# A change to a kernel

A Trainium2 kernel in raw Bass. Each change is traced through the code before it is run; then its result is given, and at the end why.

## The inputs

The reference program's inputs, by name, type and shape:

~~~text
dense_ctx: float32 [1024, 16]
ids: int32 [1024, 39]
tbl_0: float32 [1000, 16]
tbl_1: float32 [1250, 16]
tbl_2: float32 [1250, 16]
tbl_3: float32 [125000, 16]
tbl_4: float32 [12500, 16]
tbl_5: float32 [1000, 16]
tbl_6: float32 [125000, 16]
tbl_7: float32 [1250, 16]
tbl_8: float32 [125000, 16]
tbl_9: float32 [1000, 16]
tbl_10: float32 [12500, 16]
tbl_11: float32 [12500, 16]
tbl_12: float32 [125000, 16]
tbl_13: float32 [1000, 16]
tbl_14: float32 [125000, 16]
tbl_15: float32 [1250, 16]
tbl_16: float32 [12500, 16]
tbl_17: float32 [1000, 16]
tbl_18: float32 [1250, 16]
tbl_19: float32 [1000, 16]
tbl_20: float32 [1250, 16]
tbl_21: float32 [1000, 16]
tbl_22: float32 [125000, 16]
tbl_23: float32 [125000, 16]
tbl_24: float32 [1250, 16]
tbl_25: float32 [12500, 16]
tbl_26: float32 [1250, 16]
tbl_27: float32 [1000, 16]
tbl_28: float32 [1250, 16]
tbl_29: float32 [1000, 16]
tbl_30: float32 [1000, 16]
tbl_31: float32 [125000, 16]
tbl_32: float32 [1000, 16]
tbl_33: float32 [125000, 16]
tbl_34: float32 [1250, 16]
tbl_35: float32 [125000, 16]
tbl_36: float32 [12500, 16]
tbl_37: float32 [125000, 16]
tbl_38: float32 [1000, 16]
W_top1: float32 [272, 512]
b_top1: float32 [512]
W_top2: float32 [512, 256]
b_top2: float32 [256]
W_top3: float32 [256, 1]
L0_rec_w0: float32 [39, 39, 128]
L0_rec_w1: float32 [39, 64, 128]
L0_rec_w2: float32 [39, 64, 128]
L0_rec_b0: float32 [128]
L0_rec_b1: float32 [128]
L0_rec_b2: float32 [128]
~~~

## The kernel

This version passes the check below.

~~~python
from contextlib import ExitStack
import concourse.bass as bass
from concourse import mybir
F32 = mybir.dt.float32
F32R = mybir.dt.float32r
I32 = mybir.dt.int32
ALU = mybir.AluOpType
ACT = mybir.ActivationFunctionType
AX_X = mybir.AxisListType.X
P = 128
FIELDS = 39
DIM = 16
SHIFTS = FIELDS // 2 + 1
SPC = P // FIELDS
ROWS0 = SPC * FIELDS
CHUNKS0 = -(-SHIFTS // SPC)
XROWS = FIELDS + CHUNKS0 * SPC - 1
UNITS = 128
HALF = UNITS // 2
CHUNKS = (FIELDS + 1) // 2
N = 512
DPT = N // P
TPB = DIM // DPT
PAIRS = CHUNKS // 2
PAIRS0 = -(-CHUNKS0 // 2)
KINDS = {1: "PVPUPVPPVP", 0: "UUUU", 2: "UUPVPUVPVP"}
ORDER = (1, 0, 2)
WHOLE_SLOTS = 6
SPLIT_SLOTS = 4
DEFER = 2
LOADS = 5
CPL = CHUNKS // LOADS
TWICE = 2
AHEAD = 2
class Tile:
    def __init__(self, first, turn=None):
        self.first, self.turn = first, turn
    def plus(self, n):
        return Tile(self.first + n, self.turn)
    def count(self, each, offset=0):
        fixed = each * self.first + offset
        return fixed if self.turn is None else self.turn * (each * TPB) + fixed
    def blocks(self, each=1, offset=0):
        fixed = each * (self.first // TPB) + offset
        return fixed if self.turn is None else self.turn * each + fixed
    def visits(self, ring, each=1, offset=0):
        fixed = each * (self.first // ring) + offset
        return fixed if self.turn is None else self.turn * (each * TPB // ring) + fixed
def wait(eng, semaphore, value):
    if not isinstance(value, int) or value > 0:
        eng.wait_ge(semaphore, value)
def build_kernel(nc, dense_ctx, ids, tables, W_top1, b_top1, W_top2, b_top2, W_top3,
                 w0, w1, w2, b0, b1, b2, y):
    B = ids.shape[0]
    BLOCKS = B // P
    TILES = BLOCKS * TPB
    CTX = dense_ctx.shape[1]
    T1 = W_top1.shape[1]
    T2 = W_top2.shape[1]
    M1, M2 = T1 // P, T2 // P
    LOOP0 = AHEAD
    TURNS = (TILES - 2 * AHEAD) // TPB
    WEIGHT_LOADS = 11
    x_rows = nc.dram_tensor("x_rows", (TILES, XROWS, N), F32, kind="Internal").ap()
    w0_k = nc.dram_tensor("w0_k", (FIELDS, XROWS, UNITS), F32, kind="Internal").ap()
    w0_h = nc.dram_tensor("w0_h", (XROWS, FIELDS, UNITS), F32, kind="Internal").ap()
    with ExitStack() as ctx:
        def sb(name, shape, dt=F32):
            return ctx.enter_context(nc.sbuf_tensor(name, shape, dt))
        def bank(name):
            return ctx.enter_context(nc.psum_tensor(name, [P, N], F32))
        def sem(name):
            return ctx.enter_context(nc.semaphore(name))
        ident = sb("ident", [P, P])
        w0s = sb("w0s", [P, CHUNKS0, UNITS])
        split_chunks = [(layer, 2 * j + i) for layer in (1, 2) for j in range(PAIRS)
                        for i in range(2) if KINDS[layer][j] != "U"]
        whole_chunks = [(layer, 2 * j + i) for layer in (1, 2) for j in range(PAIRS)
                        for i in range(2) if KINDS[layer][j] == "U"]
        w_whole = sb("w_whole", [P, len(whole_chunks), UNITS])
        w_head = sb("w_head", [P, len(split_chunks), UNITS], F32R)
        w_rest = sb("w_rest", [P, len(split_chunks), UNITS], F32R)
        bias = sb("bias", [P, 3])
        bias_t1 = sb("bias_t1", [P, M1])
        bias_t2 = sb("bias_t2", [P, M2])
        wt3 = sb("wt3", [P, M2])
        ctx_rows = sb("ctx_rows", [P, BLOCKS, CTX])
        idx_all = sb("idx_all", [P, BLOCKS, FIELDS], I32)
        idx = sb("idx", [P, FIELDS], I32)
        gathered = sb("gathered", [P, FIELDS, DIM])
        emb = sb("emb", [P, SPC, FIELDS * DIM])
        xt = sb("xt", [FIELDS, 2, N])
        x_shift = sb("x_shift", [ROWS0, CHUNKS0, N])
        x_rep = sb("x_rep", [P, LOADS + TWICE, CPL, N])
        whole = sb("whole", [P, WHOLE_SLOTS, 2, N])
        head = sb("head", [P, SPLIT_SLOTS, 2, N], F32R)
        rest = sb("rest", [P, SPLIT_SLOTS, 2, N], F32R)
        w0a, w0b = (whole[:, slot].rearrange("p a n -> p (a n)")[:, 0:CHUNKS0 * UNITS]
                    .rearrange("p (c s) -> p c s", s=UNITS) for slot in range(2))
        direct = sb("direct", [P, 2, TPB, N])
        direct01, direct2 = direct[:, 0], direct[:, 1]
        w_loaded = {layer: place.rearrange("p c n -> p (c n)")[:, 0:CHUNKS * UNITS]
                    .rearrange("p (c s) -> p c s", s=UNITS)
                    for layer, place in ((1, x_rep[:, LOADS:].rearrange("p g c n -> p (g c) n")),
                                         (2, direct[:].rearrange("p a t n -> p (a t) n")))}
        flat = x_rep[:].rearrange("p g c n -> p (g c n)")
        at = [0]
        def in_x_rep(rows, size):
            at[0] += size
            return flat[0:rows, at[0] - size:at[0]]
        wt1 = in_x_rep(P, 2 * T1).rearrange("p (c m) -> p c m", c=2)
        wt1c = in_x_rep(CTX, T1)
        wt2 = in_x_rep(P, M1 * T2).rearrange("p (c m) -> p c m", c=M1)
        assert at[0] <= TWICE * CPL * N
        h1 = in_x_rep(P, M1 * B).rearrange("p (m n) -> p m n", m=M1)
        h2 = in_x_rep(P, M2 * B).rearrange("p (m n) -> p m n", m=M2)
        ctx_t = in_x_rep(CTX, B)
        y_row = in_x_rep(1, B)
        sum01 = sb("sum01", [P, B])
        sum2 = sb("sum2", [P, B])
        z = [bank("z_even"), bank("z_odd")]
        x0_bank = [bank("x0_even"), bank("x0_odd")]
        x1_bank = bank("x1_bank")
        x2_bank = bank("x2_bank")
        whole_psum = ctx.enter_context(nc.psum_tensor("whole_psum", [P, 2, N], F32))
        mlp = [whole_psum[:, 0, :], whole_psum[:, 1, :]]
        s_w0_ext = sem("w0_extended")
        s_w0_load = sem("w0_loaded")
        s_w0_zero = sem("w0_zeroed")
        s_w0 = sem("w0_ready")
        s_w12_zero = sem("w12_zeroed")
        s_w = sem("weights_loaded")
        s_ident0 = sem("ident_zeroed")
        s_ident = sem("ident_ready")
        s_ids = sem("ids_loaded")
        s_idx = sem("idx_ready")
        s_gather = sem("gather_landed")
        s_emb = sem("emb_ready")
        s_x0 = sem("x0_transposed")
        s_xt = sem("xt_ready")
        s_stored = sem("x_rows_stored")
        s_shift = sem("x_shift_loaded")
        s_rep = [sem(f"x_rep_loaded_{g}") for g in range(LOADS + TWICE)]
        s_prod = sem("products_made")
        s_head = sem("heads_made")
        s_rest_p = sem("rests_made_by_pool")
        s_rest_v = sem("rests_made_by_vector")
        s_used = sem("products_used")
        s_split_h = sem("weight_heads_made")
        s_split = sem("weights_split")
        s_wt = sem("top_weights_loaded")
        s_x1 = sem("x1_ready")
        s_x2 = sem("x2_ready")
        s_d01 = sem("direct01_ready")
        s_d2 = sem("direct2_ready")
        s_sum01 = sem("sum01_ready")
        s_sum2 = sem("sum2_ready")
        s_ctx_t = sem("ctx_transposed")
        s_ctx = sem("ctx_ready")
        s_mm = sem("mlp_bank_full")
        s_act = sem("mlp_bank_read")
        s_out = sem("y_stored")
        def before(t, layer, j, kinds="UPV"):
            def among(which, upto=None):
                return sum(kind in kinds for kind in KINDS[which][:upto])
            here = among(layer, j)
            if t.turn is None and t.first < 0:
                return here
            last = t.turn is None and t.first == TILES - 1
            for which in ORDER[:ORDER.index(layer)]:
                if not (which == 0 and last):
                    here += among(which)
            return t.count(sum(among(which) for which in ORDER), among(0) + here)
        def number(t, layer, j, kinds):
            return before(Tile(t.first), layer, j, kinds)
        def rep_place(t, g):
            return g + LOADS if g < TWICE and t.first % 2 else g
        def wait_rep(eng, t, g):
            eng.wait_ge(s_rep[rep_place(t, g)], t.visits(2, 32, 32) if g < TWICE else t.count(32, 32))
        run_order = [(step, layer, j) for step in range(-1, TILES) for layer in ORDER
                     if (step >= 0 or layer == 0) and (step < TILES - 1 or layer != 0)
                     for j in range(len(KINDS[layer]))]
        def earlier(t, layer, j, kinds, back):
            now = run_order.index((t.first, layer, j))
            found = [x for x in run_order[:now] if KINDS[x[1]][x[2]] in kinds]
            if len(found) < back:
                return None
            step, layer, j = found[-back]
            return Tile(step, t.turn), layer, j
        def kind_of(product):
            return KINDS[product[1]][product[2]]
        def wait_used(eng, product):
            eng.wait_ge(s_used, before(*product) + 1)
        def wait_rest(eng, product):
            kind = kind_of(product)
            eng.wait_ge(s_rest_p if kind == "P" else s_rest_v, before(*product, kind) + 1)
        def split_slot(product):
            return number(*product, "PV") % SPLIT_SLOTS
        def whole_slot(product):
            return whole[:, number(*product, "UP") % WHOLE_SLOTS]
        def stage(t, layer):
            if t.turn is None and t.first < 0:
                return 0
            last = t.turn is None and t.first == TILES - 1
            return t.count(3, {1: 1, 0: 2, 2: 3}[layer] - (1 if last and layer == 2 else 0))
        def z_of(t, layer):
            return z[stage(Tile(t.first), layer) % 2]
        def steps(eng, body, turns=TURNS):
            for t in range(-AHEAD, LOOP0):
                body(Tile(t))
            with eng.Fori(0, turns) as turn:
                for k in range(TPB):
                    body(Tile(LOOP0 + k, turn))
            for t in range(LOOP0 + turns * TPB, TILES):
                body(Tile(t))
        def has_layers12(t):
            return t.turn is not None or t.first >= 0
        def has_layer0(t):
            return t.turn is not None or -1 <= t.first < TILES - 1
        def has_transposes(t):
            return t.turn is not None or t.first < TILES - AHEAD
        block = ctx.enter_context(nc.Block())
        @block.sync
        def _(sp):
            sp.dma_start(idx_all[:], ids.rearrange("(b p) f -> p b f", p=P)).then_inc(s_ids, 16)
            sp.dma_start(w0_k[:, 0:FIELDS, :], w0).then_inc(s_w0_ext, 16)
            sp.dma_start(w0_k[:, FIELDS:, :], w0[:, 0:XROWS - FIELDS, :]).then_inc(s_w0_ext, 16)
            sp.dma_start(w0_h[0:FIELDS, :, :], w0).then_inc(s_w0_ext, 16)
            sp.dma_start(w0_h[FIELDS:, :, :], w0[0:XROWS - FIELDS, :, :]).then_inc(s_w0_ext, 16)
            sp.wait_ge(s_w0_ext, 64)
            sp.wait_ge(s_w0_zero, 2)
            kf = w0_k.rearrange("h k s -> (h k) s")
            hf = w0_h.rearrange("h k s -> (h k) s")
            for r in range(SPC):
                n = CHUNKS0 - (SPC * (CHUNKS0 - 1) + r >= SHIFTS)
                rows = slice(FIELDS * r, FIELDS * (r + 1))
                sp.dma_start(w0a[rows, 0:n, :], bass.AP(
                    tensor=kf.tensor, offset=r * UNITS,
                    ap=[[(XROWS + 1) * UNITS, FIELDS], [SPC * UNITS, n], [1, UNITS]])).then_inc(s_w0_load, 16)
                c0 = 1 if r == 0 else 0
                sp.dma_start(w0b[rows, c0:n, :], bass.AP(
                    tensor=hf.tensor, offset=(SPC * c0 + r) * FIELDS * UNITS,
                    ap=[[(FIELDS + 1) * UNITS, FIELDS], [SPC * FIELDS * UNITS, n - c0],
                        [1, UNITS]])).then_inc(s_w0_load, 16)
            whole_rows = (CHUNKS - 1) * P
            sp.wait_ge(s_w12_zero, 2)
            for layer, w in ((1, w1), (2, w2)):
                rows = w.rearrange("h k s -> (h k) s")
                sp.dma_start(w_loaded[layer][:, 0:CHUNKS - 1, :],
                             rows[0:whole_rows].rearrange("(c p) s -> p c s", p=P)).then_inc(s_w, 16)
                sp.dma_start(w_loaded[layer][0:HALF, CHUNKS - 1, :], rows[whole_rows:]).then_inc(s_w, 16)
            for n, b in enumerate((b0, b1, b2)):
                sp.dma_start(bias[:, n:n + 1], b.rearrange("(s a) -> s a", a=1)).then_inc(s_w, 16)
            sp.dma_start(bias_t1[:], b_top1.rearrange("(m p) -> p m", p=P),
                         allow_slow_non_contiguous=True).then_inc(s_w, 16)
            sp.dma_start(bias_t2[:], b_top2.rearrange("(m p) -> p m", p=P),
                         allow_slow_non_contiguous=True).then_inc(s_w, 16)
            sp.dma_start(wt3[:], W_top3.rearrange("(c p) a -> p (c a)", p=P),
                         allow_slow_non_contiguous=True).then_inc(s_w, 16)
            sp.dma_start(ctx_rows[:], dense_ctx.rearrange("(b p) c -> p b c", p=P)).then_inc(s_w, 16)
            def source(row, first, pattern):
                return bass.AP(tensor=row.tensor, offset=row.offset + first * N, ap=pattern)
            def load_rep(t, groups):
                nxt = t.plus(1)
                row = x_rows[nxt.count(1)] if nxt.turn is None else x_rows[bass.ds(nxt.count(1), 1)]
                for g in groups:
                    user = t.plus(-1) if g < TWICE else t
                    if user.turn is not None or user.first >= 0:
                        sp.wait_ge(s_prod, before(user, 2, (g + 1) * (CPL // 2)))
                    elif t.first == 0 and g == 0:
                        sp.wait_ge(s_split, 1)
                    for half in range(2):
                        src = source(row, 2 * CPL * g + half, [[0, HALF], [2 * N, CPL], [1, N]])
                        place = rep_place(nxt, g)
                        sp.dma_start(x_rep[HALF * half:HALF * (half + 1), place], src).then_inc(s_rep[place], 16)
            def body(t):
                if has_layer0(t):
                    load_rep(t, range(TWICE))
                if has_transposes(t):
                    nxt = t.plus(AHEAD)
                    row = x_rows[nxt.count(1)] if nxt.turn is None else x_rows[bass.ds(nxt.count(1), 1)]
                    wait(sp, s_xt, nxt.count(1, 1))
                    now = xt[:, nxt.first % 2, :]
                    sp.dma_start(source(row, 0, [[N, FIELDS], [1, N]]), now).then_inc(s_stored, 16)
                    if has_layer0(t):
                        sp.wait_ge(s_prod, before(t, 0, PAIRS0))
                    sp.dma_start(source(row, FIELDS, [[N, XROWS - FIELDS], [1, N]]),
                                 now[0:XROWS - FIELDS, :]).then_inc(s_stored, 16)
                    wait(sp, s_stored, nxt.count(32, 32))
                    for r in range(SPC):
                        src = source(row, r, [[N, FIELDS], [SPC * N, CHUNKS0], [1, N]])
                        sp.dma_start(x_shift[FIELDS * r:FIELDS * (r + 1), :, :], src).then_inc(s_shift, 16)
                if has_layer0(t):
                    load_rep(t, range(TWICE, LOADS))
            steps(sp, body)
            sp.wait_ge(s_prod, before(Tile(TILES - 2), 2, PAIRS))
            sp.dma_start(wt1, W_top1[0:2 * P].rearrange("(c p) m -> p c m", p=P)).then_inc(s_wt, 16)
            sp.dma_start(wt1c, W_top1[2 * P:]).then_inc(s_wt, 16)
            sp.dma_start(wt2, W_top2.rearrange("(c p) m -> p c m", p=P)).then_inc(s_wt, 16)
            sp.wait_ge(s_w0_load, 16 * 2 * SPC)
            sp.wait_ge(s_out, 16)
        @block.gpsimd
        def _(pool):
            def new_indices(b):
                src = idx_all[:, b, :] if isinstance(b, int) else idx_all[:, bass.ds(b, 1), :]
                nc.gpsimd.tensor_copy(idx[:], src).then_inc(s_idx, 1)
            def gather(f):
                nc.gpsimd.indirect_dma_start(
                    gathered[:, f, :], None, tables[f],
                    bass.IndirectOffsetOnAxis(ap=idx[:, f:f + 1], axis=0)).then_inc(s_gather, 16)
            def rests(t, layer, fields):
                for j in [j for j, kind in enumerate(KINDS[layer]) if kind == "P"]:
                    product = t, layer, j
                    pool.wait_ge(s_head, before(t, layer, j, "PV") + 1)
                    nc.gpsimd.tensor_tensor(rest[:, split_slot(product)], whole_slot(product),
                                            head[:, split_slot(product)].bitcast(F32),
                                            ALU.subtract).then_inc(s_rest_p, 1)
                    if fields:
                        gather(fields.pop(0))
            pool.wait_ge(s_ids, 16)
            new_indices(0)
            pool.wait_ge(s_idx, 1)
            for f in range(FIELDS):
                gather(f)
            pool.wait_ge(s_ident0, 1)
            nc.gpsimd.affine_select(out=ident[:], in_=ident[:], compare_op=ALU.not_equal, fill=1.0, base=0,
                                    pattern=[[-1, P]], channel_multiplier=1).then_inc(s_ident, 1)
            pool.wait_ge(s_emb, 1)
            new_indices(1)
            pool.wait_ge(s_idx, 2)
            early = list(range(FIELDS))
            for f in early[:13]:
                gather(f)
            del early[:13]
            per_tile = -(-FIELDS // TPB)
            def body(t):
                if not has_layers12(t):
                    return
                ahead = t.plus(AHEAD)
                k = ahead.first % TPB
                if t.turn is None and t.first < LOOP0:
                    fields = early[:13]
                    del early[:13]
                elif t.turn is None and ahead.blocks(1, 1) >= BLOCKS:
                    fields = []
                else:
                    fields = list(range(k * per_tile, min((k + 1) * per_tile, FIELDS)))
                    if k == 0:
                        pool.wait_ge(s_emb, ahead.blocks(1, 1))
                        new_indices(ahead.blocks(1, 1))
                        pool.wait_ge(s_idx, ahead.blocks(1, 2))
                rests(t, 1, fields)
                rests(t, 2, fields)
                for f in fields:
                    gather(f)
            steps(pool, body, TURNS - 1)
        @block.scalar
        def _(act):
            act.wait_ge(s_w, 16 * WEIGHT_LOADS)
            for n, (layer, c) in enumerate(split_chunks):
                mm = nc.scalar.copy(w_head[:, n, :], w_loaded[layer][:, c, :])
            mm.then_inc(s_split_h, 1)
            def relu(out, z_rows, b):
                return nc.scalar.activation(out, z_rows, ACT.Relu, bias=b)
            def heads(t, layer, upto=None, start=0):
                split = [j for j, kind in enumerate(KINDS[layer]) if kind != "U"]
                for j in split[start:upto]:
                    product = t, layer, j
                    act.wait_ge(s_prod, before(t, layer, j) + 1)
                    last = earlier(t, layer, j, "PV", SPLIT_SLOTS)
                    if last is not None:
                        wait_used(act, last)
                    src = whole_slot(product) if kind_of(product) == "P" else whole_psum[:]
                    nc.scalar.copy(head[:, split_slot(product)], src).then_inc(s_head, 1)
            def out_layer2(t):
                act.wait_ge(s_used, before(t, 2, PAIRS))
                if t.first % TPB == 0:
                    wait(act, s_sum2, t.blocks())
                relu(direct2[:, t.first % TPB, :], z_of(t, 2)[:], bias[:, 2:3]).then_inc(s_d2, 1)
            def body(t):
                if has_layers12(t):
                    heads(t, 1, upto=3)
                    if t.turn is not None or t.first > 0:
                        out_layer2(t.plus(-1))
                if has_transposes(t):
                    nxt = t.plus(AHEAD)
                    if nxt.first % TPB == 0:
                        act.wait_ge(s_gather, nxt.blocks(16 * FIELDS, 16 * FIELDS))
                        wait(act, s_x0, nxt.count(1))
                        nc.scalar.copy(emb[:], gathered[:].rearrange("p f d -> p (f d)").unsqueeze(1)
                                       .to_broadcast([P, SPC, FIELDS * DIM])).then_inc(s_emb, 1)
                    act.wait_ge(s_x0, nxt.count(1, 1))
                    wait(act, s_stored, nxt.count(32, -32))
                    nc.scalar.copy(xt[:, nxt.first % 2, :],
                                   x0_bank[nxt.first % 2][0:FIELDS, :]).then_inc(s_xt, 1)
                if has_layers12(t):
                    heads(t, 1, start=3)
                    zz = z_of(t, 1)
                    act.wait_ge(s_used, before(t, 1, PAIRS))
                    relu(x2_bank[0:HALF, :], zz[0:HALF, :], bias[0:HALF, 1:2]).then_inc(s_x2, 1)
                    relu(x2_bank[HALF:P, :], zz[0:HALF, :], bias[0:HALF, 1:2]).then_inc(s_x2, 1)
                    if t.first % TPB == 0:
                        wait(act, s_sum01, t.blocks())
                    relu(direct01[HALF:P, t.first % TPB, :], zz[HALF:P, :],
                         bias[HALF:P, 1:2]).then_inc(s_d01, 1)
                    heads(t, 2, upto=1)
                if has_layer0(t):
                    nxt = t.plus(1)
                    zz = z_of(t, 0)
                    act.wait_ge(s_used, before(t, 0, PAIRS0))
                    relu(x1_bank[0:HALF, :], zz[0:HALF, :], bias[0:HALF, 0:1]).then_inc(s_x1, 1)
                    relu(x1_bank[HALF:P, :], zz[0:HALF, :], bias[0:HALF, 0:1]).then_inc(s_x1, 1)
                    if nxt.first % TPB == 0:
                        wait(act, s_sum01, nxt.blocks())
                    relu(direct01[0:HALF, nxt.first % TPB, :], zz[HALF:P, :],
                         bias[HALF:P, 0:1]).then_inc(s_d01, 1)
                if has_layers12(t):
                    heads(t, 2, start=1)
            steps(act, body)
            out_layer2(Tile(TILES - 1))
            act.wait_ge(s_ctx_t, 1)
            for half in range(B // N):
                nc.scalar.copy(ctx_t[:, half * N:(half + 1) * N], mlp[half][0:CTX, :]).then_inc(s_ctx, 1)
            n = 0
            for half in range(B // N):
                for m in range(M1):
                    act.wait_ge(s_mm, n + 1)
                    relu(h1[:, m, half * N:(half + 1) * N], mlp[n % 2], bias_t1[:, m:m + 1]).then_inc(s_act, 1)
                    n += 1
                for m in range(M2):
                    act.wait_ge(s_mm, n + 1)
                    relu(h2[:, m, half * N:(half + 1) * N], mlp[n % 2], bias_t2[:, m:m + 1]).then_inc(s_act, 1)
                    n += 1
                act.wait_ge(s_mm, n + 1)
                nc.scalar.copy(y_row[:, half * N:(half + 1) * N], mlp[n % 2][0:1, :]).then_inc(s_act, 1)
                n += 1
            act.wait_ge(s_act, n)
            act.dma_start(y.rearrange("b a -> a b"), y_row).then_inc(s_out, 16)
            act.wait_ge(s_out, 16)
        @block.vector
        def _(dve):
            for w in (w0a, w0b):
                nc.vector.memset(w, 0.0).then_inc(s_w0_zero, 1)
            for w in w_loaded.values():
                nc.vector.memset(w[HALF:P, CHUNKS - 1, :], 0.0).then_inc(s_w12_zero, 1)
            nc.vector.memset(ident[:], 0.0).then_inc(s_ident0, 1)
            dve.wait_ge(s_w0_load, 16 * 2 * SPC)
            nc.vector.tensor_tensor(w0s[0:ROWS0], w0a[0:ROWS0], w0b[0:ROWS0], ALU.add).then_inc(s_w0, 1)
            dve.wait_ge(s_w0, 1)
            dve.wait_ge(s_w, 16 * WEIGHT_LOADS)
            for n, (layer, c) in enumerate(whole_chunks):
                nc.vector.tensor_copy(w_whole[:, n, :], w_loaded[layer][:, c, :])
            dve.wait_ge(s_split_h, 1)
            for n, (layer, c) in enumerate(split_chunks):
                last = nc.vector.tensor_tensor(w_rest[:, n, :], w_loaded[layer][:, c, :],
                                               w_head[:, n, :].bitcast(F32), ALU.subtract)
            last.then_inc(s_split, 1)
            def product(t, layer, j, xk, x0, rows):
                now = t, layer, j
                if kind_of(now) == "V":
                    out = whole_psum
                    last = earlier(t, layer, j, "V", 1)
                    if last is not None:
                        wait_rest(dve, last)
                else:
                    out = whole_slot(now)
                    last = earlier(t, layer, j, "UP", WHOLE_SLOTS)
                    if last is not None and kind_of(last) == "U":
                        wait_used(dve, last)
                    elif last is not None:
                        wait_rest(dve, last)
                width = x0.shape[1]
                nc.vector.tensor_tensor(out[0:rows, 0:width, :],
                                        xk[0:rows, :].unsqueeze(1).to_broadcast([rows, width, N]),
                                        x0, ALU.mult).then_inc(s_prod, 1)
            def rest_of(product):
                dve.wait_ge(s_head, before(*product, "PV") + 1)
                nc.vector.tensor_tensor(rest[:, split_slot(product)], whole_psum[:],
                                        head[:, split_slot(product)].bitcast(F32),
                                        ALU.subtract).then_inc(s_rest_v, 1)
            def layer12(t, layer, xk, between):
                later = []
                for j in range(PAIRS):
                    if layer == 1 and (2 * j) % CPL == 0:
                        wait_rep(dve, t, 2 * j // CPL)
                    c = 2 * j % CPL
                    product(t, layer, j, xk, x_rep[:, rep_place(t, 2 * j // CPL), c:c + 2, :], P)
                    if KINDS[layer][j] == "V":
                        later.append(j)
                    if j in between:
                        between[j]()
                    while later and (later[0] <= j - DEFER or j == PAIRS - 1 or
                                     KINDS[layer][j + 1] == "V"):
                        rest_of((t, layer, later.pop(0)))
            def add_dims(out, direct, t, done):
                b = t.blocks()
                cols = out[:, b * P:(b + 1) * P] if t.turn is None else out[:, bass.ds(b * P, P)]
                nc.vector.tensor_reduce(cols, direct[:].rearrange("p t (d b) -> p b (t d)", d=DPT),
                                        AX_X, ALU.add).then_inc(done, 1)
            def add_layer2(t):
                dve.wait_ge(s_d2, t.count(1, 1))
                add_dims(sum2, direct2, t, s_sum2)
            def add_layers01(t):
                dve.wait_ge(s_d01, t.count(2, 2))
                add_dims(sum01, direct01, t, s_sum01)
            def body(t):
                if has_layers12(t):
                    dve.wait_ge(s_x1, t.count(2, 2))
                    ends = t.first % TPB == 0 and (t.turn is not None or t.first > 0)
                    layer12(t, 1, x1_bank, {4: lambda: add_layer2(t.plus(-1))} if ends else {})
                if has_layer0(t):
                    nxt = t.plus(1)
                    dve.wait_ge(s_xt, nxt.count(1, 1))
                    dve.wait_ge(s_shift, nxt.count(16 * SPC, 16 * SPC))
                    for j in range(PAIRS0):
                        c = slice(2 * j, min(2 * j + 2, CHUNKS0))
                        product(t, 0, j, x0_bank[nxt.first % 2], x_shift[:, c, :], ROWS0)
                if has_layers12(t):
                    dve.wait_ge(s_x2, t.count(2, 2))
                    ends = t.first % TPB == TPB - 1
                    layer12(t, 2, x2_bank, {1: lambda: add_layers01(t)} if ends else {})
            steps(dve, body)
            add_layer2(Tile(TILES - 1))
        @block.tensor
        def _(pe):
            pe.wait_ge(s_ident, 1)
            pe.wait_ge(s_w0, 1)
            pe.wait_ge(s_split, 1)
            def layer12(t, layer, j):
                zz = z_of(t, layer)
                now = t, layer, j
                if kind_of(now) == "U":
                    pe.wait_ge(s_prod, before(*now) + 1)
                    terms = [(w_whole[:, whole_chunks.index((layer, 2 * j + i)), :], whole_slot(now)[:, i, :])
                             for i in range(2)]
                else:
                    wait_rest(pe, now)
                    terms = []
                    for i in range(2):
                        n = split_chunks.index((layer, 2 * j + i))
                        hd, rs = head[:, split_slot(now), i, :], rest[:, split_slot(now), i, :]
                        terms += [(w_rest[:, n, :], hd), (w_head[:, n, :], hd), (w_head[:, n, :], rs)]
                for i, (w, x) in enumerate(terms):
                    mm = nc.tensor.matmul(zz[:], w, x, start=(j == 0 and i == 0),
                                          stop=(j == PAIRS - 1 and i == len(terms) - 1))
                mm.then_inc(s_used, 1)
            def layer0(t, j):
                pe.wait_ge(s_prod, before(t, 0, j) + 1)
                for i in range(2 * j, min(2 * j + 2, CHUNKS0)):
                    mm = nc.tensor.matmul(z_of(t, 0)[:], w0s[0:ROWS0, i, :],
                                          whole_slot((t, 0, j))[0:ROWS0, i - 2 * j, :],
                                          start=(i == 0), stop=(i == CHUNKS0 - 1))
                mm.then_inc(s_used, 1)
            def body(t):
                if has_layers12(t):
                    wait(pe, s_d01, t.count(2, 1))
                    for j in range(2):
                        layer12(t, 1, j)
                if has_transposes(t):
                    nxt = t.plus(AHEAD)
                    if nxt.first % TPB == 0:
                        wait(pe, s_emb, nxt.blocks(1, 1))
                    if has_layers12(t):
                        pe.wait_ge(s_prod, before(t.plus(-1), 0, PAIRS0))
                    out = x0_bank[nxt.first % 2]
                    for i in range(DPT):
                        d = nxt.first % TPB * DPT + i
                        rows = emb[:].rearrange("p r (f d) -> p (r f) d", d=DIM)[:, :, d]
                        mm = nc.tensor.transpose(out[0:ROWS0, i * P:(i + 1) * P], rows, ident[:])
                    mm.then_inc(s_x0, 1)
                if has_layers12(t):
                    for j in range(2, PAIRS):
                        layer12(t, 1, j)
                if has_layer0(t):
                    if has_layers12(t):
                        wait(pe, s_d2, t.count(1))
                    for j in range(PAIRS0):
                        layer0(t, j)
                if has_layers12(t):
                    if has_layer0(t):
                        wait(pe, s_d01, t.count(2, 2))
                    else:
                        wait(pe, s_d2, t.count(1))
                    for j in range(PAIRS):
                        layer12(t, 2, j)
            steps(pe, body)
            for b in range(BLOCKS):
                mm = nc.tensor.transpose(mlp[b * P // N][0:CTX, b * P % N:b * P % N + P], ctx_rows[:, b, :], ident[:])
            mm.then_inc(s_ctx_t, 1)
            pe.wait_ge(s_ctx, 2)
            pe.wait_ge(s_wt, 48)
            pe.wait_ge(s_sum01, BLOCKS)
            pe.wait_ge(s_sum2, BLOCKS)
            n = 0
            for half in range(B // N):
                cols = slice(half * N, (half + 1) * N)
                for m in range(M1):
                    pe.wait_ge(s_act, n - 1) if n >= 2 else None
                    units = slice(m * P, (m + 1) * P)
                    nc.tensor.matmul(mlp[n % 2], wt1[:, 0, units], sum01[:, cols], start=True, stop=False)
                    nc.tensor.matmul(mlp[n % 2], wt1[:, 1, units], sum2[:, cols], start=False, stop=False)
                    nc.tensor.matmul(mlp[n % 2], wt1c[:, units], ctx_t[:, cols], start=False,
                                     stop=True).then_inc(s_mm, 1)
                    n += 1
                h1_done = n
                for m in range(M2):
                    pe.wait_ge(s_act, h1_done)
                    for c in range(M1):
                        mm = nc.tensor.matmul(mlp[n % 2], wt2[:, c, m * P:(m + 1) * P], h1[:, c, cols],
                                              start=(c == 0), stop=(c == M1 - 1))
                    mm.then_inc(s_mm, 1)
                    n += 1
                pe.wait_ge(s_act, n)
                for c in range(M2):
                    mm = nc.tensor.matmul(mlp[n % 2][0:1, :], wt3[:, c:c + 1], h2[:, c, cols],
                                          start=(c == 0), stop=(c == M2 - 1))
                mm.then_inc(s_mm, 1)
                n += 1
def kernel(**inputs):
    import numpy as np
    import concourse.bacc as bacc
    from concourse.bass_utils import run_bass_kernel_spmd
    tables = [f"tbl_{f}" for f in range(FIELDS)]
    rest = ["W_top1", "b_top1", "W_top2", "b_top2", "W_top3",
            "L0_rec_w0", "L0_rec_w1", "L0_rec_w2", "L0_rec_b0", "L0_rec_b1", "L0_rec_b2"]
    nc = bacc.Bacc("TRN2", target_bir_lowering=False, num_devices=1)
    arrays, aps = {}, {}
    for name in ["dense_ctx", "ids"] + tables + rest:
        a = np.ascontiguousarray(inputs[name])
        arrays["in_" + name] = a
        aps[name] = nc.dram_tensor("in_" + name, a.shape, mybir.dt.from_np(a.dtype), kind="ExternalInput").ap()
    y = nc.dram_tensor("y", (inputs["ids"].shape[0], 1), F32, kind="ExternalOutput").ap()
    build_kernel(nc, aps["dense_ctx"], aps["ids"], [aps[t] for t in tables], *[aps[n] for n in rest], y)
    result = run_bass_kernel_spmd(nc, [arrays], core_ids=[0])
    return result.results[0]["y"]
~~~

## The check

Each version is built for the chip and then run in the instruction-level simulator with its race detector on. The run must end, and the outputs must be finite and agree with the reference within bounds. A version can fail by a data race, a semaphore race, a deadlock, NaN or inf, wrong values, a read of memory that it has not written, or a refusal by the build. The simulator fills memory that was never written with NaN and refuses most reads of bytes that still belong to an earlier tile.

## Change 1, to the kernel above

~~~diff
--- before.py
+++ after.py
@@ -23,14 +23,21 @@
 TPB = DIM // DPT
 PAIRS = CHUNKS // 2
 PAIRS0 = -(-CHUNKS0 // 2)
-KINDS = {1: "PVPUPVPPVP", 0: "UUUU", 2: "UUPVPUVPVP"}
+KINDS = {1: "UVPPUVPPVP", 0: "UUUU", 2: "UUUVPUVPVP"}
 ORDER = (1, 0, 2)
 WHOLE_SLOTS = 6
 SPLIT_SLOTS = 4
+GATHERS_BETWEEN = 10
+HEADS_IN_1 = 3
+HEADS_IN_2 = 1
+TRANSPOSES_AFTER = 2
+ADD_2_AFTER = 4
+ADD_01_AFTER = 1
 DEFER = 2
 LOADS = 5
 CPL = CHUNKS // LOADS
 TWICE = 2
+TOGETHER = 2
 AHEAD = 2
 class Tile:
     def __init__(self, first, turn=None):
@@ -97,12 +104,13 @@
         rest = sb("rest", [P, SPLIT_SLOTS, 2, N], F32R)
         w0a, w0b = (whole[:, slot].rearrange("p a n -> p (a n)")[:, 0:CHUNKS0 * UNITS]
                     .rearrange("p (c s) -> p c s", s=UNITS) for slot in range(2))
-        direct = sb("direct", [P, 2, TPB, N])
-        direct01, direct2 = direct[:, 0], direct[:, 1]
+        direct01 = sb("direct01", [P, TOGETHER, N])
+        direct2 = sb("direct2", [P, TOGETHER, N])
+        part = sb("part", [P, P])
         w_loaded = {layer: place.rearrange("p c n -> p (c n)")[:, 0:CHUNKS * UNITS]
                     .rearrange("p (c s) -> p c s", s=UNITS)
                     for layer, place in ((1, x_rep[:, LOADS:].rearrange("p g c n -> p (g c) n")),
-                                         (2, direct[:].rearrange("p a t n -> p (a t) n")))}
+                                         (2, whole[:, 2:5].rearrange("p w a n -> p (w a) n")))}
         flat = x_rep[:].rearrange("p g c n -> p (g c n)")
         at = [0]
         def in_x_rep(rows, size):
@@ -153,6 +161,8 @@
         s_x2 = sem("x2_ready")
         s_d01 = sem("direct01_ready")
         s_d2 = sem("direct2_ready")
+        s_part01 = sem("part01_ready")
+        s_part2 = sem("part2_ready")
         s_sum01 = sem("sum01_ready")
         s_sum2 = sem("sum2_ready")
         s_ctx_t = sem("ctx_transposed")
@@ -308,15 +318,20 @@
                 nc.gpsimd.indirect_dma_start(
                     gathered[:, f, :], None, tables[f],
                     bass.IndirectOffsetOnAxis(ap=idx[:, f:f + 1], axis=0)).then_inc(s_gather, 16)
-            def rests(t, layer, fields):
-                for j in [j for j, kind in enumerate(KINDS[layer]) if kind == "P"]:
+            def rests(t, layer, fields, refill=None):
+                split = [j for j, kind in enumerate(KINDS[layer]) if kind == "P"]
+                for j in split:
                     product = t, layer, j
+                    if j == split[-1] and refill is not None:
+                        refill()
                     pool.wait_ge(s_head, before(t, layer, j, "PV") + 1)
                     nc.gpsimd.tensor_tensor(rest[:, split_slot(product)], whole_slot(product),
                                             head[:, split_slot(product)].bitcast(F32),
                                             ALU.subtract).then_inc(s_rest_p, 1)
-                    if fields:
+                    if layer == 2 and fields:
                         gather(fields.pop(0))
+                for f in fields:
+                    gather(f)
             pool.wait_ge(s_ids, 16)
             new_indices(0)
             pool.wait_ge(s_idx, 1)
@@ -338,6 +353,7 @@
                     return
                 ahead = t.plus(AHEAD)
                 k = ahead.first % TPB
+                refill = None
                 if t.turn is None and t.first < LOOP0:
                     fields = early[:13]
                     del early[:13]
@@ -346,13 +362,12 @@
                 else:
                     fields = list(range(k * per_tile, min((k + 1) * per_tile, FIELDS)))
                     if k == 0:
-                        pool.wait_ge(s_emb, ahead.blocks(1, 1))
-                        new_indices(ahead.blocks(1, 1))
-                        pool.wait_ge(s_idx, ahead.blocks(1, 2))
-                rests(t, 1, fields)
-                rests(t, 2, fields)
-                for f in fields:
-                    gather(f)
+                        def refill():
+                            pool.wait_ge(s_emb, ahead.blocks(1, 1))
+                            new_indices(ahead.blocks(1, 1))
+                            pool.wait_ge(s_idx, ahead.blocks(1, 2))
+                rests(t, 1, fields[:GATHERS_BETWEEN], refill)
+                rests(t, 2, fields[GATHERS_BETWEEN:])
             steps(pool, body, TURNS - 1)
         @block.scalar
         def _(act):
@@ -374,12 +389,12 @@
                     nc.scalar.copy(head[:, split_slot(product)], src).then_inc(s_head, 1)
             def out_layer2(t):
                 act.wait_ge(s_used, before(t, 2, PAIRS))
-                if t.first % TPB == 0:
-                    wait(act, s_sum2, t.blocks())
-                relu(direct2[:, t.first % TPB, :], z_of(t, 2)[:], bias[:, 2:3]).then_inc(s_d2, 1)
+                if t.first % TOGETHER == 0:
+                    wait(act, s_sum2, t.visits(TOGETHER))
+                relu(direct2[:, t.first % TOGETHER, :], z_of(t, 2)[:], bias[:, 2:3]).then_inc(s_d2, 1)
             def body(t):
                 if has_layers12(t):
-                    heads(t, 1, upto=3)
+                    heads(t, 1, upto=HEADS_IN_1)
                     if t.turn is not None or t.first > 0:
                         out_layer2(t.plus(-1))
                 if has_transposes(t):
@@ -394,28 +409,28 @@
                     nc.scalar.copy(xt[:, nxt.first % 2, :],
                                    x0_bank[nxt.first % 2][0:FIELDS, :]).then_inc(s_xt, 1)
                 if has_layers12(t):
-                    heads(t, 1, start=3)
+                    heads(t, 1, start=HEADS_IN_1)
                     zz = z_of(t, 1)
                     act.wait_ge(s_used, before(t, 1, PAIRS))
                     relu(x2_bank[0:HALF, :], zz[0:HALF, :], bias[0:HALF, 1:2]).then_inc(s_x2, 1)
                     relu(x2_bank[HALF:P, :], zz[0:HALF, :], bias[0:HALF, 1:2]).then_inc(s_x2, 1)
-                    if t.first % TPB == 0:
-                        wait(act, s_sum01, t.blocks())
-                    relu(direct01[HALF:P, t.first % TPB, :], zz[HALF:P, :],
+                    if t.first % TOGETHER == 0:
+                        wait(act, s_sum01, t.visits(TOGETHER))
+                    relu(direct01[HALF:P, t.first % TOGETHER, :], zz[HALF:P, :],
                          bias[HALF:P, 1:2]).then_inc(s_d01, 1)
-                    heads(t, 2, upto=1)
+                    heads(t, 2, upto=HEADS_IN_2)
                 if has_layer0(t):
                     nxt = t.plus(1)
                     zz = z_of(t, 0)
                     act.wait_ge(s_used, before(t, 0, PAIRS0))
                     relu(x1_bank[0:HALF, :], zz[0:HALF, :], bias[0:HALF, 0:1]).then_inc(s_x1, 1)
                     relu(x1_bank[HALF:P, :], zz[0:HALF, :], bias[0:HALF, 0:1]).then_inc(s_x1, 1)
-                    if nxt.first % TPB == 0:
-                        wait(act, s_sum01, nxt.blocks())
-                    relu(direct01[0:HALF, nxt.first % TPB, :], zz[HALF:P, :],
+                    if nxt.first % TOGETHER == 0:
+                        wait(act, s_sum01, nxt.visits(TOGETHER))
+                    relu(direct01[0:HALF, nxt.first % TOGETHER, :], zz[HALF:P, :],
                          bias[HALF:P, 0:1]).then_inc(s_d01, 1)
                 if has_layers12(t):
-                    heads(t, 2, start=1)
+                    heads(t, 2, start=HEADS_IN_2)
             steps(act, body)
             out_layer2(Tile(TILES - 1))
             act.wait_ge(s_ctx_t, 1)
@@ -492,22 +507,28 @@
                     while later and (later[0] <= j - DEFER or j == PAIRS - 1 or
                                      KINDS[layer][j + 1] == "V"):
                         rest_of((t, layer, later.pop(0)))
-            def add_dims(out, direct, t, done):
+            def add_dims(out, direct, t, done, partial):
                 b = t.blocks()
                 cols = out[:, b * P:(b + 1) * P] if t.turn is None else out[:, bass.ds(b * P, P)]
-                nc.vector.tensor_reduce(cols, direct[:].rearrange("p t (d b) -> p b (t d)", d=DPT),
-                                        AX_X, ALU.add).then_inc(done, 1)
+                grouped = direct[:].rearrange("p t (d b) -> p b (t d)", d=DPT)
+                if t.first % TPB < TOGETHER:
+                    nc.vector.tensor_reduce(cols, grouped, AX_X, ALU.add).then_inc(done, 1)
+                else:
+                    nc.vector.tensor_reduce(part[:], grouped, AX_X, ALU.add).then_inc(partial, 1)
+                    dve.wait_ge(done, t.visits(TOGETHER))
+                    dve.wait_ge(partial, t.blocks(1, 1))
+                    nc.vector.tensor_tensor(cols, cols, part[:], ALU.add).then_inc(done, 1)
             def add_layer2(t):
                 dve.wait_ge(s_d2, t.count(1, 1))
-                add_dims(sum2, direct2, t, s_sum2)
+                add_dims(sum2, direct2, t, s_sum2, s_part2)
             def add_layers01(t):
                 dve.wait_ge(s_d01, t.count(2, 2))
-                add_dims(sum01, direct01, t, s_sum01)
+                add_dims(sum01, direct01, t, s_sum01, s_part01)
             def body(t):
                 if has_layers12(t):
                     dve.wait_ge(s_x1, t.count(2, 2))
-                    ends = t.first % TPB == 0 and (t.turn is not None or t.first > 0)
-                    layer12(t, 1, x1_bank, {4: lambda: add_layer2(t.plus(-1))} if ends else {})
+                    ends = t.first % TOGETHER == 0 and (t.turn is not None or t.first > 0)
+                    layer12(t, 1, x1_bank, {ADD_2_AFTER: lambda: add_layer2(t.plus(-1))} if ends else {})
                 if has_layer0(t):
                     nxt = t.plus(1)
                     dve.wait_ge(s_xt, nxt.count(1, 1))
@@ -517,8 +538,8 @@
                         product(t, 0, j, x0_bank[nxt.first % 2], x_shift[:, c, :], ROWS0)
                 if has_layers12(t):
                     dve.wait_ge(s_x2, t.count(2, 2))
-                    ends = t.first % TPB == TPB - 1
-                    layer12(t, 2, x2_bank, {1: lambda: add_layers01(t)} if ends else {})
+                    ends = t.first % TOGETHER == TOGETHER - 1
+                    layer12(t, 2, x2_bank, {ADD_01_AFTER: lambda: add_layers01(t)} if ends else {})
             steps(dve, body)
             add_layer2(Tile(TILES - 1))
         @block.tensor
@@ -554,7 +575,7 @@
             def body(t):
                 if has_layers12(t):
                     wait(pe, s_d01, t.count(2, 1))
-                    for j in range(2):
+                    for j in range(TRANSPOSES_AFTER):
                         layer12(t, 1, j)
                 if has_transposes(t):
                     nxt = t.plus(AHEAD)
@@ -569,7 +590,7 @@
                         mm = nc.tensor.transpose(out[0:ROWS0, i * P:(i + 1) * P], rows, ident[:])
                     mm.then_inc(s_x0, 1)
                 if has_layers12(t):
-                    for j in range(2, PAIRS):
+                    for j in range(TRANSPOSES_AFTER, PAIRS):
                         layer12(t, 1, j)
                 if has_layer0(t):
                     if has_layers12(t):
@@ -589,8 +610,8 @@
             mm.then_inc(s_ctx_t, 1)
             pe.wait_ge(s_ctx, 2)
             pe.wait_ge(s_wt, 48)
-            pe.wait_ge(s_sum01, BLOCKS)
-            pe.wait_ge(s_sum2, BLOCKS)
+            pe.wait_ge(s_sum01, TILES // TOGETHER)
+            pe.wait_ge(s_sum2, TILES // TOGETHER)
             n = 0
             for half in range(B // N):
                 cols = slice(half * N, (half + 1) * N)
~~~

### Trace

1. The hunks, in order.
   - `KINDS` changes for layers 1 and 2; named constants and `TOGETHER = 2` appear.
   - `direct` splits into `direct01` and `direct2` of two tile slots each, `part` [128,128] is added, and `w_loaded[2]` moves from `direct` to `whole[:, 2:5]`.
   - `s_part01` and `s_part2` are added.
   - Pool `rests` gets `refill`, and layer 1 gathers come after its loop. The index refill moves from tile start to just before the last layer 1 P.
   - ACT indexes `direct01`/`direct2` by `TOGETHER` and waits by `visits`.
   - DVE `add_dims` sums every two tiles, the second time through `part`.
   - PE uses `TRANSPOSES_AFTER = 2`, as before, and its final waits become `TILES // TOGETHER`.

2. Space and shapes. `direct` was 2·4·512·4 = 16 KiB per partition. The two new buffers take 8 KiB and `part` 512 B. Whole chunks go from 8 to 12 (+2 KiB) and split chunks from 32 to 28 (−2 KiB in each of two buffers). The total shrinks. `whole[:, 2:5]` holds 3·1024 = 3072 floats against 20·128 = 2560 needed; `w0a`/`w0b` take 896 each in slots 0 and 1. No overlap.

3. Is `w_loaded[2]` overwritten before its readers finish? Products of step −1 write slots 0..3, and step 0 writes slot 4 first. The readers are ACT (`w_head`, then `s_split_h`) and DVE (`w_whole`, `w_rest`, then `s_split`). PE opens with `pe.wait_ge(s_split, 1)`, then transposes (`s_x0`); ACT then fills `xt` (`s_xt`), and DVE waits on `s_xt` before its first product. All reads therefore precede the first overwrite. The memset of chunk 19 (slot 4) precedes the DMA through `s_w12_zero`. Closed.

4. Ring periods. `UP` per step: layer 1 has U0,P2,P3,U4,P6,P7,P9 (7), layer 0 has 4, layer 2 has U0,U1,U2,P4,U5,P7,P9 (7). That is 18 per step and 72 per turn, and 72 % 6 = 0. `PV` is 8 + 6 = 14 per step, 56 per turn, and 56 % 4 = 0. 14 is not a multiple of 4, but slots come from `number` on `t.first` 2..5, which repeats correctly each turn; tiles 30 and 31 also continue the series.

5. DVE layer 1, a middle step. V1 is deferred to j=3 (1 <= 3−2); products P2 and P3 reuse slots of the preceding step's U2 and P4. U4 reuses U5; P6 and P7 reuse P7 and P9. V5's `rest_of` comes at j=7, before V8's product; V8's comes at j=9. P9 reuses the slot of this step's U0, which PE consumes first. ACT needs products V1, P2, P3 before the transposes, and DVE makes all three without needing the transposes. Of this step's products, PE needs only U0 and V1 before them. No cycle.

6. Layers 0 and 2. Layer 0 products reuse slots of P2, P3, U4, P6: U4 is used after the transposes, and P6's head follows `xt` on ACT. Layer 2: U0,U1 wait on rests P7,P9; U2,P4,U5 wait on layer 0 products 0,1,2. PE layer 0 needs `s_d2 >= t`, supplied by `out_layer2(t-1)` early in the ACT body. V3's head is taken before the layer 0 relu, and for its buffer its product needs only V8's rest. `rest_of` V3 runs at j=5, V6 at j=7, V8 at j=9. Split slots four back: V3→P6, P4→P7, V6→V8, P7→P9, V8→V3, P9→P4, all used earlier on PE. Closed.

7. Can ACT's earlier sum wait deadlock? At step 1, with nxt=2, ACT waits `s_sum01 >= 1` after its layer 2 head. DVE runs `add_layers01(1)` after layer 2 j=1, with `s_d01 >= 4`: tile 0 gives two, tile 1's layer 0 came in step 0, and tile 1's layer 1 relu precedes this ACT wait. The add is even before V3, whose head ACT already took. At loop first=5 the wait is visits 3+2·turn, met by sums after tiles 1, 3 and 5. `out_layer2(2)` in step 3 waits `s_sum2 >= 1`, made in step 2 at j=4. At that point DVE waits `s_d2 >= 2`, from ACT after three heads whose products j=1..3 are already out, and V1's rest is done at j=3. No cycle.

8. `add_dims` values. Tile 1: 1 % 4 < 2, so it writes `cols` of block 0. Tile 3: the reduce goes to `part`; then `done >= visits = 1` (one earlier sum) and `partial >= 1`. Loop first=5: block 1+turn, first form; first=3: block turn, done 1+2·turn, partial turn+1. Tile 31: done 15, partial 8. The total is 16 = 32/2 for B = 1024, matching PE. Does the add read unlanded data? The Trainium skill says a same-engine read after a write on VectorE needs a semaphore; both `dve.wait_ge(done, ...)` and `dve.wait_ge(partial, ...)` provide it. The rearrange gives [128,128,8] reduced to [128,128].

9. `part` is shared by both sums: is its rewrite ordered? After `add_layers01(3)`, ACT waits `s_sum01 >= 2` in step 3, then makes `s_d2` = 4, which `add_layer2(3)` awaits. In the other direction, `out_layer2(4)` waits `s_sum2 >= 2` in step 5 before the `s_d01` that tile 7 awaits. At tile 31 there is no layer 0, so no such ACT wait; but later DVE products raise `s_prod`, ACT heads wait on it, and `out_layer2(31)` raises the `s_d2` DVE waits on. ScalarE and VectorE queues are strict FIFO, as the Trainium skill's PSUM page states, so the earlier add is behind that chain. Closed.

10. Pool refill. At tile 2, `ahead` is 4, `s_emb >= 2`. ACT makes it in step 2 after three heads and after `s_gather` for block 1, whose 39 gathers were issued as 13 early, 13 in tile 0 and 13 in tile 1 (10 + 3). The refill sits before P9, and nothing ACT needs for `emb` depends on P9 of this tile. Layer 1 gathers follow the loop, hence follow the refill. `s_emb` implies the old gathers landed, so `idx` and `gathered` are free. `s_idx` reaches blocks+2 = 3. Later tiles pass 10, 10 and 9 fields, all in layer 1; block 2 is issued by tile 5, before ACT's wait at step 6. The last Pool turn covers tiles 22..25 and block 7; tile 26 onward gives no fields.

11. `direct01`/`direct2` reuse: even tiles wait on the preceding pair's sum, odd tiles write slot 1 later in the same ACT order. Layer 0 of tile 2 is guarded by `nxt.visits`; tile 2's layer 1 repeats the wait. Both halves are written before each reduce. Operands are SBUF fp32 on VectorE, so no new operand is illegal.

12. Forecast: no fault remains. The riskiest new access is the reuse of `part` between the two sums, closed by `dve.wait_ge(s_d2, t.count(1, 1))` and ACT's sum waits; next is `w_loaded[2]` inside `whole`, closed by `pe.wait_ge(s_split, 1)` and the `s_xt` chain. The version should pass.

Verdict before the run: it passes the check (chance of passing: 86 in 100).

### Result

The version passed the check.

## Why change 1 passed

A near version failed with a data race:

~~~text
RaceCondition: Single-core race (core 0)
READ(part) without proper synchronization with prior op WRITE(part) which is DVE instruction #162, but this READ is only synchronized with DVE instructions through #155.
Prior Instruction I-2325 : DVE TensorReduce wait:S[direct01_ready]>=R[DVE_tmp_2231] out=[dt.float32@part_set:[[128, 128], [1, 128]]] in=[dt.float32@direct01_set:[[1024, 128], [1, 128], [128, 8]]] op=AluOpType.add axis=AxisListType.X 
[cut]
~~~

From that version to this one:

~~~diff
--- before.py
+++ after.py
@@ -162,4 +162,6 @@
         s_d01 = sem("direct01_ready")
         s_d2 = sem("direct2_ready")
+        s_part01 = sem("part01_ready")
+        s_part2 = sem("part2_ready")
         s_sum01 = sem("sum01_ready")
         s_sum2 = sem("sum2_ready")
@@ -506,20 +508,21 @@
                                      KINDS[layer][j + 1] == "V"):
                         rest_of((t, layer, later.pop(0)))
-            def add_dims(out, direct, t, done):
+            def add_dims(out, direct, t, done, partial):
                 b = t.blocks()
                 cols = out[:, b * P:(b + 1) * P] if t.turn is None else out[:, bass.ds(b * P, P)]
-                begins = t.first % TPB < TOGETHER
-                last = nc.vector.tensor_reduce(cols if begins else part[:],
-                                               direct[:].rearrange("p t (d b) -> p b (t d)", d=DPT),
-                                               AX_X, ALU.add)
-                if not begins:
-                    last = nc.vector.tensor_tensor(cols, cols, part[:], ALU.add)
-                last.then_inc(done, 1)
+                grouped = direct[:].rearrange("p t (d b) -> p b (t d)", d=DPT)
+                if t.first % TPB < TOGETHER:
+                    nc.vector.tensor_reduce(cols, grouped, AX_X, ALU.add).then_inc(done, 1)
+                else:
+                    nc.vector.tensor_reduce(part[:], grouped, AX_X, ALU.add).then_inc(partial, 1)
+                    dve.wait_ge(done, t.visits(TOGETHER))
+                    dve.wait_ge(partial, t.blocks(1, 1))
+                    nc.vector.tensor_tensor(cols, cols, part[:], ALU.add).then_inc(done, 1)
             def add_layer2(t):
                 dve.wait_ge(s_d2, t.count(1, 1))
-                add_dims(sum2, direct2, t, s_sum2)
+                add_dims(sum2, direct2, t, s_sum2, s_part2)
             def add_layers01(t):
                 dve.wait_ge(s_d01, t.count(2, 2))
-                add_dims(sum01, direct01, t, s_sum01)
+                add_dims(sum01, direct01, t, s_sum01, s_part01)
             def body(t):
                 if has_layers12(t):
~~~

The easiest place to break was the new second half of `add_dims`. On tiles with `t.first % TPB >= TOGETHER`, VectorE writes `part` with `tensor_reduce` and its next instruction reads `part`, along with the earlier sum in `cols`.

The line that holds the `part` read is `dve.wait_ge(partial, t.blocks(1, 1))`, met only by the reduce's `.then_inc(partial, 1)`: 1 at tile 3, 8 at tile 31. `dve.wait_ge(done, t.visits(TOGETHER))` covers `cols`: 1 at tile 3, 15 at tile 31. `s_part01` and `s_part2` are separate, so one sum's increment cannot meet the other's wait.

The near version issued the reduce and `tensor_tensor(cols, cols, part[:], ALU.add)` back to back, with one `last.then_inc(done, 1)`. Its message names that pair's write: DVE instruction #162, a TensorReduce (I-2325) with out `part_set` and in `direct01_set`; the read of `part` was synchronized only through #155. The reading instruction is cut, but the added `tensor_tensor` is the only reader of `part`.

The rule for VectorE: a same-engine read after write needs a wait or an explicit drain, and, as the Trainium skill's VectorE page says, the automatic DRAIN does not make it safe.

On a chip. No chip run of this version is shown, and a pass in the simulator leaves that open.

The trace in hindsight. The forecast was right. Step 8 decided it: it quotes both waits, recounts 1 and 1 at tile 3, 15 and 8 at tile 31, and cites the same-engine rule that the near run broke.



Step 12 ranks reuse of `part` between the two sums first, while the near run broke the read inside one sum, already closed in step 8. Step 9's close for tile 31 rests on an inference: the page's strict FIFO wording is taken to put the add ahead of later products' completions.

The pass settles, in the simulator only, the doubts over `w_loaded[2]` in `whole`, the moved refill and the cycles of steps 5 to 7.

To carry over. When a reduction is split so that a VectorE instruction reads a scratch tile and a running sum that earlier VectorE instructions wrote, check that each of those writes is covered before the read, for example by an exact wait on its own increment or on that of a later VectorE compute instruction, or by an explicit drain.
